# A change to a kernel

A Trainium2 kernel in raw Bass. Each change is traced through the code before it is run; then its result is given, and at the end why.

## The inputs

The reference program's inputs, by name, type and shape:

~~~text
L0_attn_x: float32 [16, 1024, 256]
L0_attn_ln_gamma: float32 [256]
L0_attn_ln_beta: float32 [256]
L0_attn_Wq: float32 [256, 256]
L0_attn_bq: float32 [256]
L0_attn_Wk: float32 [256, 256]
L0_attn_bk: float32 [256]
L0_attn_Wv: float32 [256, 256]
L0_attn_bv: float32 [256]
L0_attn_Wo: float32 [256, 256]
L0_attn_bo: float32 [256]
L0_ffn_combine_weights: float32 [2048, 8]
L0_ffn_top_idx: int32 [512, 8]
L0_ffn_W1: float32 [8, 256, 1024]
L0_ffn_b1: float32 [8, 1024]
L0_ffn_W2: float32 [8, 1024, 256]
L0_ffn_b2: float32 [8, 256]
L0_c: float32 [16, 256]
L0_wmod: float32 [256, 1536]
~~~

## The kernel

This version passes the check below. Parts that the changes do not touch are left out, as marked.

~~~python
from contextlib import ExitStack
import concourse.bass as bass
import numpy as np
from concourse import mybir
F32 = mybir.dt.float32
BF16 = mybir.dt.bfloat16
I32 = mybir.dt.int32
U32 = mybir.dt.uint32
ALU = mybir.AluOpType
ACT = mybir.ActivationFunctionType
AX = mybir.AxisListType
P = 128
HEADS = 16
NG = 4
HG = HEADS // NG
DMA = 16
EPS = 1e-5
NMOD = 7
M_SA, M_CA1, M_A2, M_GA, M_SB, M_CB1, M_GB = range(NMOD)
Q_TERMS = (0, 1, 2, 0, 1, 0)
K_TERMS = (0, 0, 0, 1, 1, 2)
MASKED = -1.0e30
def wait_apart(eng, sem, value):
    eng.wait_ge(sem, value)
    eng.nop(nofuse=True)
def reuse(eng, sem, value):
    if not isinstance(value, int) or value > 0:
        eng.wait_ge(sem, value)
def split3(eng, link, src, hi, rest, mid, lo):
    link(eng.tensor_copy(hi, src))
    link(eng.tensor_tensor(rest, src, hi, ALU.subtract))
    link(eng.tensor_copy(mid, rest))
    return eng.tensor_tensor(lo, rest, mid, ALU.subtract)
def build(nc, a, out):
    x = a["L0_attn_x"]
    B, L, D = x.shape
    DH = D // HEADS
    T = L // P
    KC = D // P
    ROWS = len(Q_TERMS) * DH
    _, E, = a["L0_ffn_combine_weights"].shape
    SEL = a["L0_ffn_combine_weights"].shape[0]
# ... lines 43 to 46 left out
    mods_d = nc.dram_tensor("mods", [B, NMOD, D], F32, kind="Internal").ap()
    out_bias_d = nc.dram_tensor("out_bias_parts", [B, 3, D], BF16, kind="Internal").ap()
    b2_d = nc.dram_tensor("b2_parts", [3, E * D], BF16, kind="Internal").ap()
    q_d = nc.dram_tensor("q_parts", [B, NG, 3, DH * HG, L], BF16, kind="Internal").ap()
    k_d = nc.dram_tensor("k_parts", [B, NG, 3, DH * HG, L], BF16, kind="Internal").ap()
    v_d = nc.dram_tensor("v_ones", [B, NG, P, T * HG * 2 * DH], F32, kind="Internal").ap()
    max_d = nc.dram_tensor("neg_max", [NG, 3, HG * T, P], BF16, kind="Internal").ap()
    att_d = nc.dram_tensor("att", [B, NG, P, L], F32, kind="Internal").ap()
    tok_d = nc.dram_tensor("tok_rows", [SEL, D + E], F32, kind="Internal").ap()
    sum_d = nc.dram_tensor("sum_rows", [SEL + P, D], F32, kind="Internal").ap()
    with ExitStack() as outer:
        keep = lambda n, s, d: outer.enter_context(nc.sbuf_tensor(n, s, d))
        ident = keep("ident", [P, P], F32)
        mask = keep("mask", [P, 512], F32)
        wo = keep("wo", [P, KC, D], F32)
        ones3 = keep("ones3", [3, P], BF16)
        rsx = keep("rsx", [P, B, T], F32)
        nmx = keep("nmx", [P, B, T], F32)
        ps = outer.enter_context(nc.psum_tensor("ps", [P, 8, 512], F32))
        with ExitStack() as middle:
            unit0 = FirstUnit(nc, middle, L)
            with ExitStack() as front:
                early = lambda n, s, d: front.enter_context(nc.sbuf_tensor(n, s, d))
                cos_t = early("cos_t", [P, L], F32)
                sin_t = early("sin_t", [P, L], F32)
                w_all = early("w_all", [P, KC, 3 * D], F32)
# ... lines 73 to 79 stand in the diff
            phase3(nc, a, ffn, ps, ident, wo, ones3, rsx, nmx, mods_d, out_bias_d, b2_d, att_d, tok_d, sum_d, out)
            phase4(nc, a, ffn, ps, ident, mask, ones3, tok_d, sum_d, out)
def phase0(nc, a, ps, ident, mask, cos_t, sin_t, w_all, wo, bcol, ones3, mods_d, out_bias_d, b2_d, tok_d):
    B, _, D = mods_d.shape
    KC = D // P
    E = tok_d.shape[1] - D
    DH = D // HEADS
    L = cos_t.shape[1]
    T = L // P
    HALF_DH = DH // 2
    scale = DH ** -0.5
    with ExitStack() as ctx:
        sb = lambda n, s, d: ctx.enter_context(nc.sbuf_tensor(n, s, d))
        sem = lambda n: ctx.enter_context(nc.semaphore(n))
# ... lines 94 to 132 left out
        block = ctx.enter_context(nc.Block())
        loads = [
# ... lines 135 to 142 left out
            (ident[:, :], a["const_ident"]),
            (mask[:, :], a["const_mask"]),
# ... lines 145 to 151 left out
        for which, name in enumerate(("L0_attn_bq", "L0_attn_bk")):
            cols = a[name].rearrange("(g h i e) -> e g i h", g=NG, h=HG, e=2)
            for odd in range(2):
                for g in range(NG):
                    small.append((braw[32 * g:32 * g + 32, 2 * which + odd:2 * which + odd + 1], cols[odd, g]))
        LOADED = DMA * (len(loads) + len(small))
        @block.sync
        def _(sp):
# ... lines 160 to 166 left out
            sp.dma_start(mods_d, rows[:, :, :]).then_inc(stored, DMA)
# ... lines 168 to 173 left out
        def _(act):
            act.wait_ge(loaded, LOADED)
            nc.scalar.activation(e[:, :], c[:, :], ACT.Exp, scale=-1.0).then_inc(exp_done, 1)
            for n, tab in enumerate((cos_t, sin_t)):
# ... lines 178 to 181 left out
        def _(pe):
            pe.wait_ge(loaded, LOADED)
            pe.wait_ge(silu_done, 1)
            for k in range(KC):
                last = pe.transpose(ps[:, 0, k * B:(k + 1) * B], silu[:, k * P:(k + 1) * P], ident[0:B, 0:B])
# ... lines 187 to 209 left out
            for n in range(2):
                for half in range(2):
                    reuse(pe, tab_copied, 2 * n + half - 1)
                    for t in range(4):
                        last = pe.transpose(ps[:, 6 + half, t * P:(t + 1) * P], rope_x[:, n, 4 * half + t, :], ident[:, :])
                    last.then_inc(tab_done, 1)
        @block.vector
        def _(dve):
            n = [0]
            def link(ins):
                n[0] += 1
                ins.then_inc(chain, 1)
                dve.wait_ge(chain, n[0])
# ... lines 223 to 225 left out
            link(dve.tensor_scalar(e[:, :], e[:, :], 1.0, None, ALU.add))
            link(dve.reciprocal(e[:, :], e[:, :]))
            dve.tensor_tensor(silu[:, :], c[:, :], e[:, :], ALU.mult).then_inc(silu_done, 1)
            for k in range(KC):
                for which in range(2):
                    src = w_raw[:, k, which * D:(which + 1) * D].rearrange("p (g h i e) -> p e g i h", g=NG, h=HG, e=2)
                    for odd in range(2):
                        ins = dve.tensor_copy(w_raw_p[:, k, 2 * which + odd, :].rearrange("p (g i h) -> p g i h", g=NG, h=HG),
# ... lines 234 to 242 left out
            for k in range(KC):
                dve.tensor_scalar(w_all[:, k, 0:D], w_raw_p[:, k, 0:2, :].rearrange("p c n -> p (c n)"),
                                  gamma[:, k:k + 1], scale, ALU.mult, ALU.mult)
                dve.tensor_scalar(w_all[:, k, D:2 * D], w_raw_p[:, k, 2:4, :].rearrange("p c n -> p (c n)"),
                                  gamma[:, k:k + 1], None, ALU.mult)
                dve.tensor_scalar(w_all[:, k, 2 * D:3 * D], w_raw[:, k, 2 * D:3 * D], gamma[:, k:k + 1], None, ALU.mult)
# ... lines 249 to 252 left out
            link(dve.tensor_copy(mod[:, :, :].rearrange("b m d -> b (m d)"),
                                 ps[0:B, 1:4, :].rearrange("b n d -> b (n d)")))
            gates = mod[:, 2:6:3, :]
            link(dve.tensor_scalar(sign[:, :, :], gates, 0.0, 2.0, ALU.is_ge, ALU.mult))
            link(dve.scalar_tensor_tensor(size[:, :, :], gates, -1.0, gates, ALU.mult, ALU.max))
            link(dve.tensor_scalar(size[:, :, :], size[:, :, :], 0.25, None, ALU.max))
            link(dve.scalar_tensor_tensor(rows[:, M_GA:M_GB + 1:M_GB - M_GA, :], sign[:, :, :], -1.0, size[:, :, :],
                                          ALU.add, ALU.mult))
            link(dve.tensor_copy(rows[:, M_SA, :], mod[:, 0, :]))
            link(dve.tensor_copy(rows[:, M_SB, :], mod[:, 3, :]))
            link(dve.tensor_scalar(rows[:, M_CA1, :], mod[:, 1, :], 1.0, None, ALU.add))
            link(dve.tensor_scalar(rows[:, M_CB1, :], mod[:, 4, :], 1.0, None, ALU.add))
            link(dve.tensor_tensor(rows[:, M_A2, :], rows[:, M_GA, :], rows[:, M_CA1, :], ALU.mult))
            dve.wait_ge(bias_done, 1)
            link(dve.tensor_tensor(bvcol[:, :], ps[:, 5, 0:256:128], bvcol[:, :], ALU.add))
            dve.tensor_copy(bvx[:, :, :], bvcol[:, :].rearrange("p (k o) -> p k o", o=1).to_broadcast([P, KC, B])) \
               .then_inc(bv_spread, 1)
            link(dve.tensor_tensor(ob[:, :], mod[:, 0, :], bo[:, :], ALU.add))
            dve.wait_ge(bv_done, 1)
            link(dve.tensor_tensor(ob[:, :], ps[0:B, 0, 256:512], ob[:, :], ALU.add))
            link(dve.tensor_tensor(ob[:, :], ob[:, :], rows[:, M_GA, :], ALU.mult))
            split3(dve, link, ob[:, :], ob3[:, 0, :], ob_rest[:, :], ob3[:, 1, :], ob3[:, 2, :]).then_inc(rows_done, 1)
            link(dve.tensor_tensor(bcol[:, :], ps[:, 4, 0:512:128], braw[:, :], ALU.add))
# ... lines 276 to 282 stand in the diff
    NV = HG * 2 * (D // HEADS)
# ... lines 284 to 289 stand in the diff
    with ExitStack() as ctx:
        sb = lambda n, s, d: ctx.enter_context(nc.sbuf_tensor(n, s, d))
        sem = lambda n: ctx.enter_context(nc.semaphore(n))
        pair = lambda n: (sem(n + "0"), sem(n + "1"))
        xin = sb("xin", [P, RING, T, D], F32)
        mods = sb("mods_b", [P, RING, 2, D], F32)
# ... lines 296 to 303 stand in the diff
        eps = sb("eps", [P, 1], F32)
        x_t = sb("x_t", [P, 2, KC, W], F32)
        m1 = sb("m1", [P, 2, W], F32)
        rest = sb("rest", [P, 2, 2, W], F32)
        stage = sb("stage", [P, 2, 3, 4, L], BF16)
        v_st = sb("v_st", [P, 2, NG, T, NV], F32)
        x_in = tuple(sem(f"p1_x_in{r}") for r in range(RING))
# ... lines 311 to 316 stand in the diff
        statx, stath = sem("p1_statx"), sem("p1_stath")
        h1_done, h_mul, h_done, first_done = sem("p1_h1"), sem("p1_h_mul"), sem("p1_h"), sem("p1_first_h")
        xn_done = sem("p1_xn")
        xt_done, xt_copied = sem("p1_xt"), sem("p1_xt_copied")
        qk_done, v_done, v_copied = sem("p1_qk"), sem("p1_v"), sem("p1_v_copied")
        rope_mul, rope_done = sem("p1_rope_mul"), sem("p1_rope")
        hi_done, rest_done, mid_done, lo_done = sem("p1_hi"), sem("p1_rest"), sem("p1_mid"), sem("p1_lo")
        stage_stored, v_stored = pair("p1_stage_stored"), pair("p1_v_stored")
        block = ctx.enter_context(nc.Block())
        def parts(n, part):
            b, pr = n // NP, n % NP
            blk, which = pr // 2, pr % 2
            return stage[:, b % 2, part, 2 * which:2 * which + 2, blk * W:(blk + 1) * W]
        def half(n, e):
# ... lines 331 to 337 stand in the diff
            return (b, k) if 0 <= b < B else (None, None)
        def normed_in(s):
            b, k = batch_at(s, 5)
            if b is not None and k < 7:
# ... lines 342 to 347 stand in the diff
            eng.wait_ge(mid_done, last + 1)
            eng.wait_ge(lo_done, last + 1)
            for e in range(2):
                for g in range(NG):
                    eng.dma_start((q_d, k_d)[which][b, g, :, 32 * e:32 * e + 32, :].rearrange("s r t -> r s t"),
                                  stage[32 * g:32 * g + 32, p, :, 2 * which + e, :]).then_inc(stage_stored[p], DMA)
        @block.sync
        def _(sp):
            def load(b):
                r = b % RING
                if b == RING:
                    sp.wait_ge(first_done, T)
                elif b > RING:
                    sp.wait_ge(h_done, (b - RING) * T)
                sp.dma_start(xin[:, r], x[b].rearrange("(t p) d -> p t d", p=P)).then_inc(x_in[r], DMA)
                sp.dma_start(mods[:, r], mods_d[b, 0:2, :].partition_broadcast(P)) \
# ... lines 364 to 379 stand in the diff
                    load_unit(sp, 0, 0, unit0.q, unit0.k, unit0.v, q_d, k_d, v_d, unit0.qk_in, unit0.v_in)
                store(b)
            sp.wait_ge(unit0.qk_in, DMA * 9)
# ... lines 383 to 389 stand in the diff
                r = b % RING
                if k == 0:
                    dve.wait_ge(x_in[r], (b // RING + 1) * DMA)
                    reuse(dve, agx_done, b)
# ... lines 394 to 410 stand in the diff
                if b == 0:
                    dve.wait_ge(h_mul, t + 1)
                    dve.tensor_tensor(h[:, 0, t, :], h[:, 0, t, :], mods[:, 0, M_SA, :], ALU.add).then_inc(first_done, 1)
                    dve.wait_ge(first_done, t + 1)
# ... lines 415 to 432 stand in the diff
                reuse(dve, rope_done, n)
                at = slice(blk * W, (blk + 1) * W)
                for e in range(2):
                    c = 2 * which + e
                    dve.scalar_tensor_tensor(m1[:, e, :], half(n, e), bcol[:, c:c + 1], cos_t[:, at], ALU.add, ALU.mult)
                for e in range(2):
                    c = 2 * which + e
                    ins = dve.scalar_tensor_tensor(half(n, e), half(n, e), bcol[:, c:c + 1], sin_t[:, at], ALU.add, ALU.mult)
                ins.then_inc(rope_mul, 1)
            def combine(n):
                dve.wait_ge(rope_mul, n + 1)
                dve.tensor_tensor(half(n, 1), m1[:, 0, :], half(n, 1), ALU.subtract)
                dve.tensor_tensor(half(n, 0), m1[:, 1, :], half(n, 0), ALU.add).then_inc(rope_done, 1)
            def take_rest(n):
                dve.wait_ge(hi_done, n + 1)
                reuse(dve, lo_done, n - 1)
                dve.tensor_tensor(rest[:, n % 2], turned(n), parts(n, 0), ALU.subtract).then_inc(rest_done, 1)
            def slot(s):
                n = (s - 1) // 2
                if s % 2 == 1 and 0 <= n < B * NP:
                    multiply(n)
                n = (s - 2) // 2
                if s % 2 == 0 and 0 <= n - 1 < B * NP:
# ... lines 456 to 486 stand in the diff
                nc.scalar.activation(xin[:, b % RING, t, :], xin[:, b % RING, t, :], ACT.Identity,
                                     bias=nmx[:, b, t:t + 1], scale=rsx[:, b, t:t + 1]).then_inc(h1_done, 1)
            def second_norm(b, t):
                p = b % 2
                if t == 0:
                    act.wait_ge(stath, b + 1)
                nc.scalar.activation(h[:, p, t, :], h[:, p, t, :], ACT.Identity, bias=nmh[:, p, t:t + 1],
                                     scale=rsh[:, p, t:t + 1]).then_inc(xn_done, 1)
            def copy_x(b, t, last):
                act.wait_ge(xt_done, b * T + last + 1)
                blk, at = t // 4, t % 4
                if at == 0:
                    reuse(act, v_done, (b - 1) * T + 4 * blk + 4)
                nc.scalar.copy(x_t[:, blk, :, at * P:(at + 1) * P],
                               ps[:, PS_X, t % 2 * D:t % 2 * D + D].rearrange("p (k n) -> p k n", k=KC)).then_inc(xt_copied, 1)
            def copy_v(b, t):
                p = b % 2
                act.wait_ge(v_done, b * T + t // 2 * 2 + 2)
                if t == 0:
                    reuse(act, v_stored[p], b // 2 * (DMA * NG))
                dst = v_st[:, p, :, t, :].rearrange("p g (h n) -> p g h n", h=HG)[:, :, :, 0:D // HEADS]
                nc.scalar.copy(dst, ps[:, PS_V, t % 2 * D:t % 2 * D + D].rearrange("p (g h n) -> p g h n", g=NG, h=HG)) \
                  .then_inc(v_copied, 1)
            def high(n):
                act.wait_ge(rope_done, n + 1)
                b = n // NP
                if n % NP == 0:
                    reuse(act, stage_stored[b % 2], b // 2 * (DMA * STORES))
                nc.scalar.copy(parts(n, 0), turned(n)).then_inc(hi_done, 1)
            def middle(n):
# ... lines 517 to 528 stand in the diff
                n = (s - 3) // 2
                if s % 2 == 1 and 0 <= n < B * NP:
                    high(n)
                if s % 2 == 0 and 2 <= s <= B * T:
                    for t in (s - 2, s - 1):
                        copy_v(t // T, t % T)
# ... lines 535 to 541 stand in the diff
                    for t in tiles:
                        second_norm(b, t)
# ... lines 544 to 550 stand in the diff
                p, r = b % 2, b % RING
                if t == 0:
                    pool.wait_ge(mod_in[r], (b // RING + 1) * DMA)
                reuse(pool, xt_done, (b - 2) * T + t + 1)
                pool.wait_ge(h1_done, b * T + t + 1)
                pool.tensor_tensor(h[:, p, t, :], xin[:, r, t, :], mods[:, r, M_CA1, :], ALU.mult).then_inc(h_mul, 1)
# ... lines 557 to 567 stand in the diff
                if s % 2 == 0 and 0 <= n < B * NP:
                    low(n)
# ... lines 570 to 575 stand in the diff
                pe.wait_ge(xn_done, b * T + t + 1)
                reuse(pe, xt_copied, b * T + first)
                for k in range(KC):
                    ins = pe.transpose(ps[:, PS_X, t % 2 * D + k * P:t % 2 * D + (k + 1) * P], h[:, b % 2, t, k * P:(k + 1) * P], ident[:, :])
                ins.then_inc(xt_done, 1)
            def project(n):
                b, blk, which = n // NP, n % NP // 2, n % 2
                pe.wait_ge(xt_copied, b * T + 4 * blk + 4)
                reuse(pe, rest_done, n - QR + 1)
                for e in range(2):
                    c = 2 * which + e
                    for k in range(KC):
                        ins = pe.matmul(half(n, e), w_all[:, k, c * P:(c + 1) * P], x_t[:, blk, k, :],
                                        start=(k == 0), stop=(k == KC - 1))
                ins.then_inc(qk_done, 1)
            def values(b, t):
                reuse(pe, v_copied, b * T + t // 2 * 2)
                o = ps[:, PS_V, t % 2 * D:t % 2 * D + D]
                for k in range(KC):
                    ins = pe.matmul(o, x_t[:, t // 4, k, t % 4 * P:t % 4 * P + P], w_all[:, k, 2 * D:3 * D],
# ... lines 596 to 604 left out
                    for t in tiles:
                        turn_x(b, t, tiles[0])
            for s in range(START, B * T):
                slot(s)
class FirstUnit:
    def __init__(self, nc, stack, L):
        T = L // P
# ... lines 612 to 617 stand in the diff
    row = lambda d, part, n: d[b, g, part:part + n].rearrange("s (d h) t -> (s d) h t", h=HG)
    for dst, src in (
        (q[0:48], row(q_d, 0, 3)), (q[48:80], row(q_d, 0, 2)), (q[80:96], row(q_d, 0, 1)),
        (k[0:16], row(k_d, 0, 1)), (k[16:32], row(k_d, 0, 1)), (k[32:48], row(k_d, 0, 1)),
        (k[48:64], row(k_d, 1, 1)), (k[64:80], row(k_d, 1, 1)), (k[80:96], row(k_d, 2, 1)),
    ):
        sp.dma_start(dst, src).then_inc(qk_in, DMA)
    sp.dma_start(v[:, :, :, :].rearrange("p t h n -> p (t h n)"), v_d[b, g]).then_inc(v_in, DMA)
def phase2(nc, B, L, ps, ident, mask, unit0, q_d, k_d, v_d, max_d, att_d):
    T = L // P
    DH = q_d.shape[3] // HG
    ROWS = len(Q_TERMS) * DH
# ... lines 630 to 632 left out
    for c in range(2):
        block = lambda j, at: (j, at, max(j * P, c * HALF), (c + 1) * HALF - max(j * P, c * HALF))
# ... lines 635 to 644 left out
    RING = 5
# ... lines 646 to 666 left out
    PS_A, PS_B, PS_O = 0, 4, 7
    BANKS = 3
    UNITS = NG
    AHEAD = 2
    with ExitStack() as ctx:
        sb = lambda n, s, d: ctx.enter_context(nc.sbuf_tensor(n, s, d))
        sem = lambda n: ctx.enter_context(nc.semaphore(n))
        many = lambda n, k: [sem(f"{n}{i}") for i in range(k)]
        q = [unit0.q] + [sb(f"q_rows{g}", [P, HG, L], BF16) for g in range(1, UNITS)]
# ... lines 676 to 683 stand in the diff
        m3 = sb("m3", [HG * T, 2, 3, P], BF16)
        o_sb = sb("o_sb", [P, 2, HALF], F32)
# ... lines 686 to 692 stand in the diff
        m_hi, m_left, m_mid = sem("p2_m_hi"), sem("p2_m_left"), sem("p2_m_mid")
        m_parts, m_saved = sem("p2_m_parts"), sem("p2_m_saved")
        b_ready, exp_done, sel_done = sem("p2_b_ready"), sem("p2_exp"), sem("p2_sel")
        pv_done, o_copied = sem("p2_pv"), sem("p2_o_copied")
        o_stored = many("p2_o_stored", 2)
        block = ctx.enter_context(nc.Block())
        LAST = B - 1
# ... lines 700 to 709 left out
        def steps(eng, prologue, step, epilogue=lambda: None):
# ... lines 711 to 715 left out
        def _(sp):
            def load(un):
                b, g, u = un
                load_unit(sp, b, g, q[g], k[g], v[g], q_d, k_d, v_d, qk_in[g], v_in[g])
# ... lines 720 to 730 left out
            def prologue():
                for n in range(1, UNITS):
                    load(unit(0, n))
                maxima(unit(0, 0))
            def step(un, ahead):
                b, g, u = un
                final = isinstance(b, int) and b == LAST
                if not (isinstance(b, int) and b == 0 and g == 0):
                    was = prior(un)
                    if not (final and g):
                        wait_apart(sp, pv_done, was[2] * NPC + NPC)
                        load(unit(was[0], was[1] + NG))
# ... lines 743 to 752 left out
        def _(pool):
            def select(un, i):
                b, g, u = un
                wait_apart(pool, exp_done, u * NEXP + (i + 1) * HG)
                for _, at, _, _ in PIECES[i][1]:
                    own = prob[:, (g * NPC + i) % RING, :, at:at + P]
                    pool.affine_select(out=own, in_=own, compare_op=ALU.is_ge, fill=0.0, base=0,
                                       pattern=[[0, HG], [1, P]], channel_multiplier=-1).then_inc(sel_done, 1)
            def parts(un):
# ... lines 762 to 766 left out
                pool.tensor_tensor(m3[:, g % 2, 2, :], rest, m3[:, g % 2, 1, :], ALU.subtract).then_inc(m_parts, 1)
            def step(un, ahead):
                for i in range(NPC):
                    if diag(PIECES[i]):
                        select(un, i)
                    if i == 3 and ahead is not None:
                        parts(prior(ahead))
# ... lines 774 to 780 stand in the diff
        @block.vector
        def _(dve):
            def finish(un):
                b, g, u = un
                dve.wait_ge(a_free, u * NR + NR)
                late = mx[:, g % 2, :, 4:8]
                dve.tensor_tensor(late, late, mx0[:, g % 2], ALU.max).then_inc(max_done, 1)
            def negate(un):
# ... lines 789 to 791 left out
                reuse(dve, m_saved, u * DMA - DMA)
                dve.tensor_scalar(hi, src, -1.0, None, ALU.mult).then_inc(m_hi, 1)
                dve.wait_ge(m_hi, u + 1)
                dve.scalar_tensor_tensor(m_rest[:, g % 2, :], src, -1.0, hi, ALU.mult, ALU.subtract).then_inc(m_left, 1)
            def largest(un, s):
                b, g, u = un
                at = PS_A + 2 * (s % 2)
# ... lines 799 to 801 left out
                if per == 4:
                    src = ps[:, at:at + 2, :].rearrange("p b (r n) -> p b r n", r=4)
                    dst = m[:, :, 0:8:4].rearrange("p h t -> p t h")
                elif per == 2:
                    src = ps[:, at:at + 2, :].rearrange("p b (r n) -> p (b r) n", r=2)
                    dst = m[:, :, i]
                else:
                    src = ps[:, at:at + 2, 0:w]
# ... lines 810 to 819 left out
            def prologue():
                for n in range(AHEAD):
                    whole(unit(0, n), first=(n == 0))
            def step(un, ahead):
                if ahead is not None:
                    whole(ahead)
                elif un[1] == NG - AHEAD:
# ... lines 827 to 834 stand in the diff
            def copy_out(un, c):
                b, g, u = un
                act.wait_ge(pv_done, u * NPC + (FIRST_HALF if c == 0 else NPC))
                reuse(act, o_stored[c], u * DMA)
                nc.scalar.copy(o_sb[:, c, :], ps[:, PS_O, :]).then_inc(o_copied, 1)
            def exp(un, i):
                b, g, u = un
                w = width(PIECES[i])
                for h in range(HG):
                    n = i * HG + h
                    act.wait_ge(b_ready, u * NEXP + n + 1)
                    if h == 0:
                        reuse(act, pv_done, u * NPC + i - RING + 1)
                    src = ps[:, PS_B + bank(g, n), 0:w]
                    nc.scalar.activation(prob[:, (g * NPC + i) % RING, h, 0:w], src, ACT.Exp).then_inc(exp_done, 1)
# ... lines 850 to 860 left out
        def _(pe):
            def fill(un, n, first=False):
                b, g, u = un
                s, half = FILLS[n]
                at = PS_A + 2 * (s % 2) + half
# ... lines 866 to 872 left out
                if half == 0 and s - 2 == TURN:
                    reuse(pe, m_left, u)
                elif half == 0:
                    reuse(pe, a_free, u * NR + (real(s - 2) + 1 if s >= 2 else s - 1))
                todo = SLOTS[s][half]
                for r, (h, i, col, k0, w) in enumerate(todo):
                    ins = pe.matmul(ps[:, at, col:col + w], q[g][0:ROWS, h, i * P:(i + 1) * P],
                                    k[g][0:ROWS, h, k0:k0 + w], start=(r == 0), stop=True, skip_group_check=True)
                h, i, col, k0, w = todo[0]
                if k0 + w == (i + 1) * P:
                    per = len(todo)
                    own = ps[:, at, :].rearrange("p (r n) -> p r n", r=per)[:, :, w - P:w]
                    ins = pe.matmul(own, unit_b[:, :], mask_b[:, :].rearrange("p (o n) -> p o n", o=1)
# ... lines 886 to 888 left out
            def turn_max(un):
                b, g, u = un
                pe.wait_ge(max_done, u + 1)
                pe.transpose(ps[0:HG * T, PS_A + 2 * (TURN % 2), 0:P], mx[:, g % 2].rearrange("p h t -> p (h t)"),
                             ident[:, :]).then_inc(turned, 1)
            def scores_for_exp(un, i, h):
# ... lines 895 to 898 left out
                reuse(pe, exp_done, earlier(u, g, n, NEXP))
                for j, at, q0, w in PIECES[i][1]:
                    ins = pe.matmul(ps[:, PS_B + bank(g, n), at:at + w], k[g][0:AUG, h, j * P:(j + 1) * P],
                                    q[g][0:AUG, h, q0:q0 + w], start=True, stop=True)
                ins.then_inc(b_ready, 1)
            def weigh(un, i):
                b, g, u = un
                c, blocks = PIECES[i]
                if i == 0:
                    pe.wait_ge(v_in[g], b * DMA + DMA)
                    reuse(pe, o_copied, u * 2)
# ... lines 910 to 914 left out
                for j, at, q0, w in blocks:
                    for h in range(HG):
                        col = q0 - c * HALF
                        ins = pe.matmul(ps[32 * h:32 * h + 32, PS_O, col:col + w], v[g][:, j, h, :],
                                        prob[:, (g * NPC + i) % RING, h, at:at + w],
                                        start=(j == 0), stop=(i in (FIRST_HALF - 1, NPC - 1)), skip_group_check=True)
                ins.then_inc(pv_done, 1)
            def prologue():
                pe.wait_ge(consts, 2)
# ... lines 924 to 926 left out
                pe.wait_ge(ones_set, NG)
            def step(un, ahead, first=False):
                for i in range(NPC):
                    for h in range(HG):
                        scores_for_exp(un, i, h)
                        n = i * HG + h
                        if ahead is not None and n < len(FILLS):
# ... lines 934 to 946 left out
class Chosen:
    def __init__(self, nc, stack, a, SB, D):
        sb = lambda n, s, d: stack.enter_context(nc.sbuf_tensor(n, s, d))
        sem = lambda n: stack.enter_context(nc.semaphore(n))
        SEL, E = a["L0_ffn_combine_weights"].shape
        C, FF = a["L0_ffn_top_idx"].shape[0], a["L0_ffn_W1"].shape[2]
        KC, FT = D // P, FF // P
# ... lines 954 to 980 left out
def phase3(nc, a, ffn, ps, ident, wo, ones3, rsx, nmx, mods_d, out_bias_d, b2_d, att_d, tok_d, sum_d, out):
    x = a["L0_attn_x"]
    B, L, D = x.shape
    NT = ffn.NT
    SEL = NT * P
    T = L // P
    KC = D // P
    DH = D // HEADS
    SB = (sum_d.shape[0] - P) // L
    PS_A, PS_T, PS_C = 0, 2, 4
# ... lines 991 to 993 left out
    with ExitStack() as ctx:
        sb = lambda n, s, d: ctx.enter_context(nc.sbuf_tensor(n, s, d))
        sem = lambda n: ctx.enter_context(nc.semaphore(n))
# ... lines 997 to 1008 left out
        st = sb("st4", [P, NT, 6], F32)
        ag = sb("ag4", [P, NT, 2], F32)
        sd = sb("sd4", [P, NT], F32)
        rs = sb("rs4", [P, NT], F32)
        nm = sb("nm4", [P, NT], F32)
        eps = sb("eps4", [P, 1], F32)
# ... lines 1015 to 1017 left out
        xn_done, h_mul, h_done = sem("p3_xn"), sem("p3_h_mul"), sem("p3_h")
# ... lines 1019 to 1033 left out
        def load(sp, b, p):
            sp.dma_start(gate[:, p], mods_d[b, M_GA, :].partition_broadcast(P)).then_inc(small_in[p], DMA)
            sp.dma_start(ob[:, p], out_bias_d[b]).then_inc(small_in[p], DMA)
            sp.dma_start(att[:, p], att_d[b].rearrange("g p t -> p g t")).then_inc(att_in[p], DMA)
        def load_x(eng, b):
            r = b % XR
            reuse(eng, r_done, (b - XR) * T + T)
            eng.dma_start(xb[:, r], x[b].rearrange("(t p) d -> p t d", p=P)).then_inc(x_in[r], DMA)
            eng.dma_start(a2[:, r], mods_d[b, M_A2, :].partition_broadcast(P)).then_inc(x_in[r], DMA)
# ... lines 1043 to 1090 left out
        def _(dve):
            def prepare(e):
                if e == 0:
                    dve.memset(eps[:, :], EPS).then_inc(eps_set, 1)
                if 0 <= e < NT:
                    dve.wait_ge(x2_done, e + 1)
                    dve.bn_stats(st[:, e, :], ffn.x2[:, e, :]).then_inc(st_done, 1)
                if 1 <= e <= NT:
                    dve.wait_ge(st_done, e)
                    dve.bn_aggr(ag[:, e - 1, :], st[:, e - 1, :]).then_inc(ag_done, 1)
                if e == NT + 4:
                    dve.wait_ge(sd_done, 1)
                    dve.reciprocal(rs[:, :], sd[:, :]).then_inc(rs_done, 1)
                    dve.wait_ge(rs_done, 1)
                    dve.wait_ge(ag_done, NT)
                    dve.scalar_tensor_tensor(nm[:, :], ag[:, :, 0], -1.0, rs[:, :], ALU.mult, ALU.mult).then_inc(nm_done, 1)
# ... lines 1107 to 1111 left out
            def work(b, half, p):
                dve.wait_ge(small_in[p], half * (2 * DMA) + 2 * DMA)
                reuse(dve, stored[p], half * DMA)
                for k in range(KC):
                    ins = dve.tensor_tensor(wg[:, p, k, :], wo[:, k, :], gate[:, p, :], ALU.mult)
                ins.then_inc(wg_done, 1)
                for t in range(T + 2):
                    if t < T:
# ... lines 1120 to 1126 left out
                        dve.tensor_tensor(norm[:, s, :].rearrange("p (h n) -> p h n", h=HEADS), heads[:, :, 0:DH],
                                          rec[:, s, :].rearrange("p (h o) -> p h o", o=1).to_broadcast([P, HEADS, DH]),
                                          ALU.mult).then_inc(norm_done, 1)
                    if t >= 2:
# ... lines 1131 to 1134 left out
                        dve.tensor_tensor(dst, ps[:, PS_C + s, 0:D], res[:, p, t - 2, :], ALU.add).then_inc(x2_done, 1)
# ... lines 1136 to 1139 left out
        def _(act):
            def first_norm(b, t):
# ... lines 1142 to 1145 left out
                nc.scalar.activation(res[:, p, t, :], xb[:, b % XR, t, :], ACT.Identity, bias=nmx[:, b, t:t + 1],
                                     scale=rsx[:, b, t:t + 1]).then_inc(r_norm, 1)
            def choose(e):
                if e == NT + 2:
                    act.wait_ge(eps_set, 1)
                    act.wait_ge(ag_done, NT)
                    nc.scalar.activation(sd[:, :], ag[:, :, 1], ACT.Sqrt, bias=eps[:, :]).then_inc(sd_done, 1)
                n, late = divmod(e - FIRST_H, 2)
                if late == 0 and 0 <= n < NT:
# ... lines 1155 to 1158 left out
                    nc.scalar.activation(ffn.x2[:, n, :], ffn.x2[:, n, :], ACT.Identity, bias=nm[:, n:n + 1],
                                         scale=rs[:, n:n + 1]).then_inc(xn_done, 1)
# ... lines 1161 to 1174 left out
        def _(pool):
            def residual(b, t):
# ... lines 1177 to 1180 left out
                pool.tensor_tensor(res[:, p, t, :], res[:, p, t, :], a2[:, b % XR, :], ALU.mult).then_inc(r_mul, 1)
                pool.wait_ge(r_mul, b * T + t + 1)
                pool.tensor_tensor(res[:, p, t, :], res[:, p, t, :], xb[:, b % XR, t, :], ALU.add).then_inc(r_done, 1)
            def scale(e):
                n, late = divmod(e - FIRST_H, 2)
                if late == 1 and 0 <= n < NT:
                    if n == 0:
                        pool.wait_ge(ffn.loaded, ffn.LOADED)
                    pool.wait_ge(xn_done, n + 1)
# ... lines 1190 to 1232 left out
def phase4(nc, a, ffn, ps, ident, mask, ones3, tok_d, sum_d, out):
    SEL, W = tok_d.shape
    D = sum_d.shape[1]
# ... lines 1236 to 1239 left out
    KC, CT, FT, NT = D // P, C // P, FF // P, SEL // P
# ... lines 1241 to 1246 left out
    with ExitStack() as ctx:
        sb = lambda n, s, d: ctx.enter_context(nc.sbuf_tensor(n, s, d))
        sem = lambda n: ctx.enter_context(nc.semaphore(n))
# ... lines 1250 to 1257 left out
        same = sb("same", [P, 2, CT, P], F32)
# ... lines 1259 to 1289 left out
        def _(pool):
            def add(e, c):
# ... lines 1292 to 1297 left out
                pool.indirect_dma_start(
                    sum_d, bass.IndirectOffsetOnAxis(ap=dest[:, n:n + 1].bitcast(U32), axis=0),
                    ys[:, n % YR, :], None, compute_op=ALU.add).then_inc(added, DMA)
# ... lines 1301 to 1307 left out
        def _(dve):
# ... lines 1309 to 1311 left out
            dve.tensor_scalar(later[:, :], mask[:, 384:512], 0.0, None, ALU.is_lt).then_inc(chain, 1)
# ... lines 1313 to 1317 left out
            dve.tensor_scalar(away[:, :], idxf[:, :], -1.0, spare[:, :], ALU.mult, ALU.add).then_inc(chain, 1)
            dve.wait_ge(chain, 4)
            dve.tensor_scalar(away[:, :], away[:, :], float(SEL), None, ALU.add).then_inc(chain, 1)
            def repeats(e):
# ... lines 1322 to 1329 left out
                dve.tensor_tensor(twice[:, :, :], same[:, e % 2],
                                  later[:, :].rearrange("p (o n) -> p o n", o=1).to_broadcast([P, CT, P]),
                                  ALU.mult).then_inc(twice_done, 1)
# ... lines 1333 to 1337 left out
                dve.tensor_tensor(again[:, own], again[:, own], away[:, own], ALU.mult).then_inc(dest_chain, 1)
                dve.wait_ge(dest_chain, 3 * e + 2)
                dve.tensor_tensor(again[:, own], again[:, own], idxf[:, own], ALU.add).then_inc(dest_chain, 1)
                dve.wait_ge(dest_chain, 3 * e + 3)
                dve.tensor_copy(dest[:, own], again[:, own]).then_inc(dest_done, 1)
            def gate_rows(n):
# ... lines 1344 to 1348 left out
                dve.scalar_tensor_tensor(gate[:, n % 2, :], mods[:, 0, 2, :], first[:, n:n + 1], gate1[:, n % 2, :],
                                         ALU.mult, ALU.add).then_inc(gate_done, 1)
            for e in range(E):
# ... lines 1352 to 1358 left out
                for c in range(CT):
# ... lines 1360 to 1365 left out
                    dve.scalar_tensor_tensor(y[:, n % 2, :], ps[:, PS_Y + c % 2, 0:D], gx[:, e % 2, c, D + e:D + e + 1],
                                             gate[:, n % 2, :], ALU.mult, ALU.mult).then_inc(y_scaled, 1)
        @block.scalar
        def _(act):
# ... lines 1370 to 1375 left out
            for e in range(E):
                for f in range(FT):
# ... lines 1378 to 1381 left out
                    nc.scalar.activation(hid[:, f, :], ps[:, PS_H + f % 2, :], ACT.Gelu_apprx_tanh,
                                         bias=b1[:, n:n + 1]).then_inc(act_done, 1)
# ... lines 1384 to 1389 left out
        def _(pe):
            pe.wait_ge(loaded, ffn.LOADED)
            pe.transpose(ps[:, PS_S, 0:E * FT], b1r[:, :], ident[0:E * FT, 0:E * FT]).then_inc(b1_done, 1)
# ... lines 1393 to 1402 left out
            def spread(e):
# ... lines 1404 to 1465 left out
def kernel(**inputs):
# ... lines 1467 to 1474 left out
    B, L, D = arrays['L0_attn_x'].shape
# ... lines 1476 to 1482 left out
~~~

## The check

Each version is built for the chip and then run in the instruction-level simulator with its race detector on. The run must end, and the outputs must be finite and agree with the reference within bounds. A version can fail by a data race, a semaphore race, a deadlock, NaN or inf, wrong values, a read of memory that it has not written, or a refusal by the build. The simulator fills memory that was never written with NaN and refuses most reads of bytes that still belong to an earlier tile.

## Change 1, to the kernel above

~~~diff
--- before.py
+++ after.py
@@ -73,7 +73,7 @@
                 bcol = early("bcol", [P, 4], F32)
                 phase0(nc, a, ps, ident, mask, cos_t, sin_t, w_all, wo, bcol, ones3, mods_d, out_bias_d, b2_d,
                        tok_d)
-                phase1(nc, x, ps, ident, cos_t, sin_t, w_all, bcol, rsx, nmx, unit0, mods_d, q_d, k_d, v_d)
+                phase1(nc, x, ps, ident, cos_t, sin_t, w_all, bcol, rsx, nmx, unit0, mask, mods_d, q_d, k_d, v_d)
             phase2(nc, B, L, ps, ident, mask, unit0, q_d, k_d, v_d, max_d, att_d)
         with ExitStack() as back:
             ffn = Chosen(nc, back, a, SB, D)
@@ -276,7 +276,7 @@
             link(dve.tensor_scalar(bcol[:, 0:2], bcol[:, 0:2], scale, None, ALU.mult))
             split3(dve, link, b2row[:, :], b2p[:, 0, :], b2_rest[:, :], b2p[:, 1, :], b2p[:, 2, :]) \
                 .then_inc(rows_done, 1)
-def phase1(nc, x, ps, ident, cos_t, sin_t, w_all, bcol, rsx, nmx, unit0, mods_d, q_d, k_d, v_d):
+def phase1(nc, x, ps, ident, cos_t, sin_t, w_all, bcol, rsx, nmx, unit0, mask, mods_d, q_d, k_d, v_d):
     B, L, D = x.shape
     T = L // P
     KC = D // P
@@ -284,6 +284,7 @@
     W = 512
     NP = 4
     STORES = 2 * 2 * NG
+    ROWS0 = len(Q_TERMS) * (D // HEADS)
     RING = 3
     PS_X, PS_V, PS_QK, QR = 0, 1, 2, 3
     assert L == 2 * W and T == 2 * NP
@@ -296,8 +297,10 @@
         h = sb("h", [P, 2, T, D], F32)
         stx = sb("stx", [P, T, 6], F32)
         sth = sb("sth", [P, T, 6], F32)
-        agx = sb("agx", [P, 2, T, 2], F32)
-        agh = sb("agh", [P, 2, T, 2], F32)
+        sums = sb("sums", [P, 2, T], F32)
+        gap = sb("gap", [P, 2, T], F32)
+        spread = sb("spread", [P, 2, T], F32)
+        half_sum = sb("half_sum", [P, 2, T], F32)
         rsh = sb("rsh", [P, 2, T], F32)
         nmh = sb("nmh", [P, 2, T], F32)
         sd = sb("sd", [P, 2, T], F32)
@@ -311,6 +314,7 @@
         mod_in = tuple(sem(f"p1_mod_in{r}") for r in range(RING))
         stx_done, sth_done = sem("p1_stx"), sem("p1_sth")
         agx_done, agh_done = sem("p1_agx"), sem("p1_agh")
+        pool_chain = sem("p1_pool_chain")
         sdx_done, sdh_done = sem("p1_sdx"), sem("p1_sdh")
         rsx_done, rsh_done = sem("p1_rsx"), sem("p1_rsh")
         ones_set = sem("p1_ones_set")
@@ -331,7 +335,7 @@
             return ps[:, PS_QK + n % QR * 2 + 1 - e, :]
         def turned(n):
             return ps[:, PS_QK + n % QR * 2:PS_QK + n % QR * 2 + 2, :]
-        START = -23
+        START = -27
         END = B * T + 6
         def batch_at(s, lead):
             b, k = (s + lead) // T, (s + lead) % T
@@ -342,6 +346,15 @@
                 yield ((0, 1), (2, 3), (), (4,), (5,), (6,), (7,))[k], b
         def turned_in(s):
             return normed_in(s - 1)
+        def save_half(eng, which, blk, es):
+            n, at = (B - 1) * NP + 2 * blk + which, slice(blk * W, (blk + 1) * W)
+            eng.wait_ge(hi_done, n + 1)
+            eng.wait_ge(mid_done, n + 1)
+            eng.wait_ge(lo_done, n + 1)
+            for e in es:
+                for g in range(NG):
+                    eng.dma_start((q_d, k_d)[which][B - 1, g, :, 32 * e:32 * e + 32, at].rearrange("s r t -> r s t"),
+                                  stage[32 * g:32 * g + 32, 1, :, 2 * which + e, at]).then_inc(stage_stored[1], DMA)
         def save_rows(eng, b, which):
             p, last = b % 2, b * NP + NP - 2 + which
             eng.wait_ge(hi_done, last + 1)
@@ -364,16 +377,23 @@
                   .then_inc(mod_in[r], DMA)
             def store(b):
                 p = b % 2
+                if b == B - 1:
+                    save_half(sp, 0, 0, (0, 1))
+                    save_half(sp, 1, 0, (0, 1))
                 sp.wait_ge(v_copied, b * T + T)
                 for g in range(NG):
                     sp.dma_start(v_d[b, g], v_st[:, p, g].rearrange("p t n -> p (t n)")).then_inc(v_stored[p], DMA)
-                for which in range(2 if b + 1 < B else 1):
-                    save_rows(sp, b, which)
-            for b in range(RING + 1):
+                if b == B - 1:
+                    save_half(sp, 0, 1, (0, 1))
+                    save_half(sp, 1, 1, (0,))
+                else:
+                    for which in range(2):
+                        save_rows(sp, b, which)
+            for b in range(RING + 2):
                 load(b)
             for b in range(B):
-                if b + RING + 1 < B:
-                    load(b + RING + 1)
+                if b + RING + 2 < B:
+                    load(b + RING + 2)
                 if b == B - 1:
                     sp.wait_ge(v_stored[0], DMA * NG)
                     sp.wait_ge(stage_stored[0], DMA * STORES)
@@ -383,7 +403,7 @@
             sp.wait_ge(unit0.v_in, DMA)
             for p in range(2):
                 sp.wait_ge(v_stored[p], DMA * NG * (B // 2))
-                sp.wait_ge(stage_stored[p], DMA * STORES * (B // 2))
+                sp.wait_ge(stage_stored[p], DMA * STORES * (B // 2 + p))
         @block.vector
         def _(dve):
             def take_x(b, k):
@@ -394,17 +414,9 @@
                 for t in (2 * k, 2 * k + 1):
                     ins = dve.bn_stats(stx[:, t, :], xin[:, r, t, :])
                 ins.then_inc(stx_done, 1)
-            def join_x(b):
-                dve.wait_ge(stx_done, 4 * b + 4)
-                for t in range(T):
-                    ins = dve.bn_aggr(agx[:, b % 2, t, :], stx[:, t, :])
-                ins.then_inc(agx_done, 1)
             def invert_x(b):
                 dve.wait_ge(sdx_done, b + 1)
                 dve.reciprocal(rsx[:, b, :], sd[:, 0, :]).then_inc(rsx_done, 1)
-                dve.wait_ge(rsx_done, b + 1)
-                dve.scalar_tensor_tensor(nmx[:, b, :], agx[:, b % 2, :, 0], -1.0, rsx[:, b, :], ALU.mult, ALU.mult) \
-                   .then_inc(statx, 1)
             def take_h(b, t):
                 if t == 0:
                     reuse(dve, agh_done, b)
@@ -415,18 +427,10 @@
                 else:
                     dve.wait_ge(h_done, (b - 1) * T + t + 1)
                 dve.bn_stats(sth[:, t, :], h[:, b % 2, t, :]).then_inc(sth_done, 1)
-            def join_h(b):
-                dve.wait_ge(sth_done, b * T + T)
-                for t in range(T):
-                    ins = dve.bn_aggr(agh[:, b % 2, t, :], sth[:, t, :])
-                ins.then_inc(agh_done, 1)
             def invert_h(b):
-                p = b % 2
                 dve.wait_ge(sdh_done, b + 1)
-                dve.reciprocal(rsh[:, p, :], sd[:, 1, :]).then_inc(rsh_done, 1)
-                dve.wait_ge(rsh_done, b + 1)
-                dve.scalar_tensor_tensor(nmh[:, p, :], agh[:, p, :, 0], -1.0, rsh[:, p, :], ALU.mult, ALU.mult) \
-                   .then_inc(stath, 1)
+                reuse(dve, xn_done, (b - 1) * T)
+                dve.reciprocal(rsh[:, b % 2, :], sd[:, 1, :]).then_inc(rsh_done, 1)
             def multiply(n):
                 blk, which = n % NP // 2, n % 2
                 dve.wait_ge(qk_done, n + 1)
@@ -456,31 +460,29 @@
                     take_rest(n - 1)
                 if s % 2 == 0 and 0 <= n < B * NP:
                     combine(n)
-                b, k = batch_at(s, 18)
+                b, k = batch_at(s, 21)
                 if b is not None and k == 0:
                     invert_x(b)
-                b, k = batch_at(s, 6)
+                b, k = batch_at(s, 7)
                 if b is not None and k == 0:
                     invert_h(b)
-                b, k = batch_at(s, 15)
+                b, k = batch_at(s, 17)
                 if b is not None:
                     take_h(b, k)
-                    if k == T - 1:
-                        join_h(b)
-                b, k = batch_at(s, 23)
+                b, k = batch_at(s, 27)
                 if b is not None and k < 4:
                     take_x(b, k)
-                    if k == 3:
-                        join_x(b)
             dve.memset(eps[:, :], EPS)
+            dve.tensor_copy(unit0.unit_b[:, :], ident[:, :]).then_inc(unit0.consts, 1)
+            dve.tensor_copy(unit0.mask_b[:, :], mask[:, 384:512]).then_inc(unit0.consts, 1)
             for s in range(START, END):
                 slot(s)
         @block.scalar
         def _(act):
-            def root(b, which, ag, ready, done):
+            def root(b, which, ready, done):
                 reuse(act, rsh_done if which else rsx_done, b)
                 act.wait_ge(ready, b + 1)
-                nc.scalar.activation(sd[:, which, :], ag[:, b % 2, :, 1], ACT.Sqrt, bias=eps[:, :]).then_inc(done, 1)
+                nc.scalar.activation(sd[:, which, :], spread[:, which, :], ACT.Sqrt, bias=eps[:, :], scale=1.0 / D).then_inc(done, 1)
             def first_norm(b, t):
                 if t == 0:
                     act.wait_ge(statx, b + 1)
@@ -517,12 +519,12 @@
                 act.wait_ge(rest_done, n + 1)
                 nc.scalar.copy(parts(n, 1), rest[:, n % 2]).then_inc(mid_done, 1)
             def slot(s):
-                b, k = batch_at(s, 19)
+                b, k = batch_at(s, 22)
                 if b is not None and k == 0:
-                    root(b, 0, agx, agx_done, sdx_done)
-                b, k = batch_at(s, 7)
+                    root(b, 0, agx_done, sdx_done)
+                b, k = batch_at(s, 8)
                 if b is not None and k == 0:
-                    root(b, 1, agh, agh_done, sdh_done)
+                    root(b, 1, agh_done, sdh_done)
                 for tiles, b in turned_in(s - 1):
                     for t in tiles:
                         copy_x(b, t, tiles[-1])
@@ -535,7 +537,7 @@
                 n = (s - 5) // 2
                 if s % 2 == 1 and 0 <= n < B * NP:
                     middle(n)
-                b, k = batch_at(s, 17)
+                b, k = batch_at(s, 19)
                 if b is not None:
                     first_norm(b, k)
                 for tiles, b in normed_in(s):
@@ -544,7 +546,7 @@
             act.wait_ge(ones_set, 1)
             for s in range(START, END):
                 slot(s)
-            save_rows(act, B - 1, 1)
+            save_half(act, 1, 1, (1,))
         @block.gpsimd
         def _(pool):
             def modulate(b, t):
@@ -557,11 +559,43 @@
                 if b > 0:
                     pool.wait_ge(h_mul, b * T + t + 1)
                     pool.tensor_tensor(h[:, p, t, :], h[:, p, t, :], mods[:, r, M_SA, :], ALU.add).then_inc(h_done, 1)
+            links = [0]
+            def link(ins):
+                links[0] += 1
+                ins.then_inc(pool_chain, 1)
+                pool.wait_ge(pool_chain, links[0])
+            def join(b, which, st, ready, count, rooted, done):
+                pool.wait_ge(ready, count)
+                reuse(pool, rooted, b)
+                pool.tensor_tensor(sums[:, which, :], st[:, :, 1], st[:, :, 4], ALU.add)
+                pool.tensor_tensor(gap[:, which, :], st[:, :, 1], st[:, :, 4], ALU.subtract)
+                link(pool.tensor_tensor(spread[:, which, :], st[:, :, 2], st[:, :, 5], ALU.add))
+                link(pool.tensor_scalar(half_sum[:, which, :], gap[:, which, :], D / 4.0, None, ALU.mult))
+                link(pool.tensor_tensor(gap[:, which, :], gap[:, which, :], half_sum[:, which, :], ALU.mult))
+                link(pool.tensor_scalar(half_sum[:, which, :], sums[:, which, :], -0.5, None, ALU.mult))
+                pool.tensor_tensor(spread[:, which, :], spread[:, which, :], gap[:, which, :], ALU.add).then_inc(done, 1)
+            def centre(which, nm, rs):
+                return pool.tensor_tensor(nm, half_sum[:, which, :], rs, ALU.mult)
             def low(n):
                 pool.wait_ge(mid_done, n + 1)
                 pool.tensor_tensor(parts(n, 2), rest[:, n % 2], parts(n, 1), ALU.subtract).then_inc(lo_done, 1)
             def slot(s):
-                b, k = batch_at(s, 16)
+                b, k = batch_at(s, 23)
+                if b is not None and k == 0:
+                    join(b, 0, stx, stx_done, 4 * b + 4, sdx_done, agx_done)
+                b, k = batch_at(s, 9)
+                if b is not None and k == 0:
+                    join(b, 1, sth, sth_done, b * T + T, sdh_done, agh_done)
+                b, k = batch_at(s, 20)
+                if b is not None and k == 0:
+                    pool.wait_ge(rsx_done, b + 1)
+                    centre(0, nmx[:, b, :], rsx[:, b, :]).then_inc(statx, 1)
+                b, k = batch_at(s, 6)
+                if b is not None and k == 0:
+                    pool.wait_ge(rsh_done, b + 1)
+                    reuse(pool, xn_done, (b - 1) * T)
+                    centre(1, nmh[:, b % 2, :], rsh[:, b % 2, :]).then_inc(stath, 1)
+                b, k = batch_at(s, 18)
                 if b is not None:
                     modulate(b, k)
                 n = (s - 6) // 2
@@ -570,6 +604,8 @@
             pool.memset(v_st[:, :, :, :, :], 1.0).then_inc(ones_set, 1)
             for s in range(START, END + 1):
                 slot(s)
+            pool.wait_ge(lo_done, B * NP)
+            pool.memset(unit0.k[ROWS0:P], 1.0).then_inc(unit0.ones_set, 1)
         @block.tensor
         def _(pe):
             def turn_x(b, t, first):
@@ -612,6 +648,10 @@
         self.q = stack.enter_context(nc.sbuf_tensor("q_rows0", [P, HG, L], BF16))
         self.k = stack.enter_context(nc.sbuf_tensor("k_rows0", [P, HG, L], BF16))
         self.v = stack.enter_context(nc.sbuf_tensor("v_rows0", [P, T, HG, 32], F32))
+        self.unit_b = stack.enter_context(nc.sbuf_tensor("unit_b", [P, P], BF16))
+        self.mask_b = stack.enter_context(nc.sbuf_tensor("mask_b", [P, P], BF16))
+        self.ones_set = stack.enter_context(nc.semaphore("p2_ones_set"))
+        self.consts = stack.enter_context(nc.semaphore("p2_consts"))
         self.qk_in = stack.enter_context(nc.semaphore("p2_qk_in_first"))
         self.v_in = stack.enter_context(nc.semaphore("p2_v_in_first"))
 def load_unit(sp, b, g, q, k, v, q_d, k_d, v_d, qk_in, v_in):
@@ -676,8 +716,7 @@
         k = [unit0.k] + [sb(f"k_rows{g}", [P, HG, L], BF16) for g in range(1, UNITS)]
         v = [unit0.v] + [sb(f"v_rows{g}", [P, T, HG, 2 * DH], F32) for g in range(1, UNITS)]
         prob = sb("prob", [P, RING, HG, 512], F32)
-        unit_b = sb("unit_b", [P, P], BF16)
-        mask_b = sb("mask_b", [P, P], BF16)
+        unit_b, mask_b = unit0.unit_b, unit0.mask_b
         mx = sb("mx", [P, 2, HG, T], F32)
         mx0 = sb("mx0", [P, 2, HG, 4], F32)
         m_rest = sb("m_rest", [HG * T, 2, P], F32)
@@ -686,7 +725,7 @@
         qk_in = [unit0.qk_in, *many("p2_qk_in", UNITS - 1)]
         v_in = [unit0.v_in, *many("p2_v_in", UNITS - 1)]
         m_in = many("p2_m_in", UNITS)
-        ones_set, consts = sem("p2_ones_set"), sem("p2_consts")
+        ones_set, consts = unit0.ones_set, unit0.consts
         a_ready, a_free = sem("p2_a_ready"), sem("p2_a_free")
         turned = sem("p2_turned")
         max_done = sem("p2_max_done")
@@ -774,7 +813,7 @@
                 if ahead is None and un[1] == NG - AHEAD:
                     parts(unit(LAST, NG - 1))
             def prologue():
-                for g in range(NG):
+                for g in range(1, NG):
                     pool.memset(k[g][ROWS:P], 1.0).then_inc(ones_set, 1)
                 parts(unit(0, 0))
             steps(pool, prologue, step)
@@ -827,8 +866,6 @@
                     final = unit(LAST, NG - 1)
                     finish(final)
                     negate(final)
-            dve.tensor_copy(unit_b[:, :], ident[:, :]).then_inc(consts, 1)
-            dve.tensor_copy(mask_b[:, :], mask[:, 384:512]).then_inc(consts, 1)
             steps(dve, prologue, step)
         @block.scalar
         def _(act):
~~~

### Trace

1. The diff, hunk by hunk.
   - `phase1` gains the argument `mask`; `ROWS0` is new.
   - `agx`/`agh` are replaced by `sums`, `gap`, `spread`, `half_sum`, each [P,2,T].
   - Semaphore `pool_chain` is new. START goes from -23 to -27.
   - `save_half` stores half a batch; `store` uses it for batch B-1. Five loads are issued ahead instead of four. The final wait on `stage_stored[p]` becomes `B // 2 + p`.
   - On vector, `join_x`, `join_h` and the `nmx`/`nmh` products are removed. On Pool, `join` and `centre` are added. All leads move.
   - The copies to `unit_b`/`mask_b`, the memset of `unit0.k` and the semaphores `ones_set`/`consts` move to `FirstUnit` and phase 1.

2. Sizes. `half(n, e)` as one bank and `t % 2 * D` inside one bank agree with D=256, so KC=2, DH=16, T=8, W=512, L=1024. `ROWS0` is 6*16=96, so the memset covers `unit0.k[96:128]`, partition start 96.

3. Space. The old `agx` and `agh` took 128 B each; the four new tiles take 64 B each, so nothing changes there. `unit_b` and `mask_b` add 512 B to phases 0 and 1. Phase 1's large tiles (`stage` 49152, `v_st` 32768, `xin` 24576, `h` 16384, `unit0` about 20480, and the rest) come to roughly 190 KB, well under the usable 208 KiB.

4. Slots for batch b, with S=8b: vector `take_x` S-27..S-24; Pool `join` x S-23; scalar `root` S-22; vector `invert_x` S-21; Pool `centre` S-20; `first_norm` S-19+k; `modulate` S-18+k; `take_h` S-17+k; `join` h S-9; `root` S-8; `invert_h` S-7; `centre` S-6; `second_norm` from S-5. Every forward wait points at an earlier slot. For b=0 the first is s=-27, which equals START.

5. Do the backward waits make a cycle? `take_h(b,0)` waits `agh_done` >= b, which comes from `join` h of batch b-1 in Pool slot S-17, the same slot. That join waits `sth_done` >= b*T, produced in vector slot S-18, and stands before `modulate` in Pool's slot. Nothing there needs vector slot S-17. `modulate(b,0)` at S-18 waits `xt_done` for batch b-2; by `turned_in` that transpose falls at about S-20. Tile 7 falls at S-14 against S-11. The tensor loop's tail is left out; its printed functions agree. No cycle shows.

6. Loads. `range(RING + 2)` issues batches 0..4 before `store(0)`. `load(3)` waits `first_done` 8, vector slot -10; `take_x(3)` comes at -3. `load(4)` waits `h_done` 8, Pool slot -3; `take_x(4)` comes at 5. In the loop `load(b+5)` waits `h_done` (b+2)*8, reached at slot 8b+5. Could that starve on `store(b)`? The first user of that store is `copy_v` of batch b+2 at slot 8b+18 and `high` at 8b+19. `store(b)` itself ends after `low` at 8b+12, and `load(b+6)` is wanted only at 8b+21. The sync queue keeps ahead.

7. The ring overwritten by `load(b)`: `xin` and `mods` of batch b-3 are last read by Pool's `h_mul` and `h_done` products (vector `first_done` for batch 0), which are exactly the semaphores waited on.

8. `join` hazards on Pool. `sums` and `gap` have no semaphore, then `spread` is linked before `half_sum` reads `gap`. Are the first two complete? The Trainium skill's GPSIMD page says consecutive Pool instructions are no barrier between cores, yet completion joins all eight cores, and each core is strict FIFO; so completion of the third implies the first two. All are elementwise on the same partitions. Later steps are each linked, and the last `spread` add increments `done`.

9. Reuse by the next batch. `spread` and `gap` are rewritten after `reuse(pool, rooted, b)`; scalar's `root` had waited on `done`, so the last add is complete. `half_sum` is read by `centre` at S-20 and rewritten by the next join at S-15, after the link on `spread` completes Pool's earlier work. `sums` was read by a linked instruction. `stx` is rewritten after `agx_done`, `sth` after `agh_done`.

10. `rsh`/`nmh`: `invert_h` and `centre` both wait `xn_done` >= (b-1)*T, i.e. batch b-2 finished. `statx` and `stath` come from Pool after it waited `rsx_done`/`rsh_done`, so scalar's reads of both bias and scale are ordered. `eps` is written by vector before its `stx_done`; scalar sees it through Pool's `agx_done`.

11. Values. `half_sum` ends as -0.5*(mean1+mean2), the negative mean. `spread` is M2a+M2b+gap²*D/4, the pooled sum of squares for two halves of D/2, and `scale=1.0 / D` restores the variance. This rests on fields 2 and 5 of `bn_stats` being sums of squared deviations; the Trainium skill does not say. The D/4 factor fits only that layout.

12. Stores of batch B-1. Sync issues 8+8+8+4 DMAs, scalar 4, total 32 = 2*STORES. With B even, as the existing `B // 2` waits require, bank 1 totals (B/2-1)*16+32 = 16*(B/2+1) stores, equal to `B // 2 + p`. The four (which, blk) pairs each cover e=0,1 once. n=(B-1)*NP+2*blk+which matches `parts`. While blk 0 is read, blk 1 is written in other columns. Shapes are [32,3,512] on both sides.

13. `unit0.k[96:128]` against `load_unit`: those DMAs write `k[0:96]`, disjoint. `ones_set` gets 1 in phase 1 and 3 in phase 2, matching `pe.wait_ge(ones_set, NG)`. `consts` gets 2. Both live in `middle`, across both phases. `ident` and `mask` were loaded in phase 0, whose block has ended; PE already uses `ident` the same way.

14. Legality. Pool's operands are all SBUF; `tensor_tensor`, `tensor_scalar` and `memset` touch no PSUM. Whether a new tensor name repeats one in a left-out line cannot be seen.

15. Weighing. No fault was found. The riskiest access is Pool's read of `gap` two instructions after an unlinked write, closed by `link(pool.tensor_tensor(spread[:, which, :], st[:, :, 2], st[:, :, 5], ALU.add))`. The `bn_stats` layout and an unseen tensor slot order remain small doubts. The version is expected to pass.

Verdict before the run: it passes the check (chance of passing: 83 in 100).

### Result

The version passed the check. It also gave the right result on a Trainium2 chip.

## Why change 1 passed

A near version failed with a data race:

~~~text
RaceCondition: Serialization hazard (Pool instruction with Q7 core 6 writing SBUF partitions 96-111 then Pool instruction with Q7 core 0 writing SBUF partitions 96-111): the earlier instruction is Pool instruction #73 and engine Pool is only synchronized with Pool instructions through #72 when the current instruction issues; two Q7 cores both reading, or both writing, the same 16 SBUF partitions at the same time can corrupt data and hang the Pool engine (seen on trn2 hardware). Make the Pool engine wait for the earlier instruction's completion before it issues the current one.
Earlier instruction:
[cut]
~~~

From that version to this one:

~~~diff
--- before.py
+++ after.py
@@ -605,6 +605,6 @@
             for s in range(START, END + 1):
                 slot(s)
-                if s == -1:
-                    pool.memset(unit0.k[ROWS0:P], 1.0).then_inc(unit0.ones_set, 1)
+            pool.wait_ge(lo_done, B * NP)
+            pool.memset(unit0.k[ROWS0:P], 1.0).then_inc(unit0.ones_set, 1)
         @block.tensor
         def _(pe):
~~~

The fragile place is `pool.memset(unit0.k[ROWS0:P], 1.0)`. With `ROWS0` = 96 its operand starts at partition 96. The Q7 cores are counted from there, so core 0 writes 96-111. Pool's neighbouring full-height instructions start at partition 0, and there core 6 writes 96-111. Consecutive Pool instructions do not hold the cores together, so a completion wait is needed even though the tensors differ.

In the passing version that wait is `pool.wait_ge(lo_done, B * NP)`. The last `low(n)`, with n = B*NP - 1, falls in slot B*T+4 and is Pool's last compute instruction before the memset. Each core works through its queue in order, so that completion covers all earlier Pool work.

The near version issued the memset inside the loop at s = -1, with no wait. There `modulate` runs for b = 2, k = 1 and ends in the unwaited `h_done` add, after `pool.wait_ge(h_mul, ...)`. That add is likely #73, since the message says Pool was synchronized only through #72 and names core 6, then core 0, both writing 96-111.

The rule that decides the case, two cores on the same 16 partitions, comes from the message; the missing barrier between Pool instructions is on the Trainium skill's GPSIMD page.

The trace in hindsight. The forecast was right. Step 1's "All leads move" is false: `normed_in` keeps `batch_at(s, 5)`, so `second_norm` and the slots taken from it stay where they were. Step 7 is loose in calling the semaphores exactly those waited on: `load` waits on `first_done` and `h_done`, not on `h_mul`, which both of them follow. Neither slip bears on the result. The deciding place was nevertheless missed. Step 2 noted "partition start 96", and step 13 cleared the memset only as "disjoint" from the DMA rows and by its `ones_set` count; no step mentioned `pool.wait_ge(lo_done, B * NP)` or which core serves partition 96. Step 8 applied the core argument only to `join`, whose operands share a start, and step 15 ranked `gap` as the riskiest access.

Step 5 leaned on the left-out tail of the tensor loop. Step 11 guessed the `bn_stats` layout; the pass and the right result on the chip support that guess. The tensor-name doubt of step 14 is settled by the build.

To carry over. When a Pool instruction whose operand starts at another partition is moved among other Pool work, and it and an earlier Pool instruction have different Q7 cores both reading, or both writing, the same 16 SBUF partitions, check that Pool waits for the earlier instruction's completion, even when the two touch different tensors.
